# A change to a kernel

A Trainium2 kernel in Tile. Each change is traced through the code before it is run; then its result is given, and at the end why.

## The inputs

From the reference program:

~~~python
kernel_name = 'mk_macaron_d1_jaxref_r2_50e679'
~~~

The reference program's inputs, by name, type and shape:

~~~text
L0_attn_x: float32 [4, 4096, 512]
L0_attn_qkv_w: float32 [1536, 512]
L0_attn_qkv_b: float32 [1536]
L0_attn_rpb: float32 [16, 25]
L0_attn_proj_w: float32 [512, 512]
L0_attn_proj_b: float32 [512]
L0_ffn_weight: float32 [512, 512]
L0_ffn_bias: float32 [512]
~~~

## The kernel

This version passes the check below. Parts that the changes do not touch are left out, as marked.

~~~python
from contextlib import ExitStack
import concourse.bass as bass
import concourse.tile as tile
from concourse import mybir
from concourse.masks import make_identity
from concourse._compat import with_exitstack
F32 = mybir.dt.float32
F16 = mybir.dt.float16
BF16 = mybir.dt.bfloat16
I32 = mybir.dt.int32
F8 = mybir.dt.float8e4
AF = mybir.ActivationFunctionType
ALU = mybir.AluOpType
AX = mybir.AxisListType
PSUM = bass.MemoryType.PSUM
DRAM = bass.MemoryType.DRAM
P = 128
HEADS = 16
NK = 13
NS = NK // 2
QN = 30
KN = QN + NK - 1
QR = 32
KV = 3 * KN
GROUP = 4
GT = GROUP * P
MAXB = 18
PSB = 6
RING = 8 * P
QB = 32
Q_MAX = 7.5
Q_EPS = 1e-30
LN_EPS = 1e-5
F8_SCALE = 64.0
BELOW_ONE = 1.0 - 2.0 ** -24
MASKED = -1e38
XS = 4.0
PS = 1024.0
QO, KO, VO, PO, FO = 0, 512, 1024, 1536, 2048
# ... lines 40 to 52 left out
):
    nc = tc.nc
    n_batch, length, dim = x.shape
    xf = x.rearrange("b l c -> (b l) c")
    of = out.rearrange("b l c -> (b l) c")
    KC = dim // P
    D = dim // HEADS
    NB = dim // QB
    NREL = 2 * NK - 1
    NT = n_batch * length // P
    NG = length // GT
    QSCALE = D ** -0.5
    assert D == QB == 32 and KC == 4 and rpb.shape == (HEADS, NREL) and length % GT == 0
    const = ctx.enter_context(tc.tile_pool(name="const", bufs=1))
    dram = ctx.enter_context(tc.tile_pool(name="dram", bufs=2, space=DRAM))
    ps_m = ctx.enter_context(tc.tile_pool(name="ps_m", bufs=3, space=PSUM))
    ps_s = ctx.enter_context(tc.tile_pool(name="ps_s", bufs=1, space=PSUM))
    ps_v = ctx.enter_context(tc.tile_pool(name="ps_v", bufs=1, space=PSUM))
    xp = ctx.enter_context(tc.tile_pool(name="xp", bufs=23))
    yp = ctx.enter_context(tc.tile_pool(name="yp", bufs=1))
    sm = ctx.enter_context(tc.tile_pool(name="sm", bufs=2))
    q8p = ctx.enter_context(tc.tile_pool(name="q8p", bufs=1))
    hlp = ctx.enter_context(tc.tile_pool(name="hlp", bufs=1))
    xtp = ctx.enter_context(tc.tile_pool(name="xtp", bufs=3))
    x2p = ctx.enter_context(tc.tile_pool(name="x2p", bufs=2))
    vtp = ctx.enter_context(tc.tile_pool(name="vtp", bufs=2))
    ident = const.tile([P, P], F32, name="ident")
    make_identity(nc, ident)
    nudge = const.tile([P, 1], F32, name="nudge")
    nc.gpsimd.memset(nudge, -(2.0 ** -28) * (1 + 2.0 ** -10))
    least = const.tile([P, 2 * NB], F32, name="least")
    nc.vector.memset(least, F8_SCALE * XS * Q_EPS)
    p_scale = const.tile([P, MAXB], F32, name="p_scale")
    nc.vector.memset(p_scale, PS)
    minus_half = const.tile([P, 2], F32, name="minus_half")
    nc.gpsimd.memset(minus_half, -0.5)
    wt = const.tile([P, 2, KC, 5 * dim], F16, name="wt")
    half_ffn_b = const.tile([P, dim], F32, name="half_ffn_b")
    after_b = const.tile([P, dim], F32, name="after_b")
    qk_b = const.tile([P, 2, KC], F32, name="qk_b")
    coef = const.tile([P, 4], F32, name="coef")
    cf, cp, alpha = coef[:, 0:1], coef[:, 1:2], coef[:, 2:3]
    table = const.tile([P, 3, KC, KN], F32, name="table")
    halo = const.tile([P, KC, 2, 2, KN], F16, name="halo")
    def bc(t, n):
        return t.unsqueeze(2).to_broadcast([t.shape[0], t.shape[1], n])
    def blocks(t):
        return t.rearrange("p (n q) -> p n q", q=QB)
    def product(pm, lhs, rhs):
        n = 0
        for a, b in ((0, 1), (1, 0), (0, 0)):
            for c in range(KC):
                nc.tensor.matmul(
                    pm, lhs(a, c), rhs(b, c), start=(n == 0), stop=(n == 3 * KC - 1)
                )
                n += 1
    slots = {}
    def begin(slot, stage, rank=5):
        slots.setdefault(slot, []).append((rank, stage))
    def run_slot(slot):
        for _, stage in sorted(slots.pop(slot, ()), key=lambda e: e[0]):
            for n, rank in stage:
                begin(slot + n, stage, rank)
                break
    xs, ys = {}, {}
    def load(t):
        xs[t] = xp.tile([P, dim], F32, tag="x", name=f"x{t}")
        nc.sync.dma_start(out=xs[t], in_=xf[t * P : (t + 1) * P, :])
    def statistics(t, which, mv):
        st = sm.tile([P, 6], F32, tag=f"st{which}", name=f"st{which}_{t}")
        nc.vector.bn_stats(st, xs[t])
        nc.vector.bn_aggr(mv, st)
    def factors(t, which, mv, n=1):
        rs = sm.tile([P, n], F32, tag=f"rs{which}{n}", name=f"rs{which}_{t}")
        nc.gpsimd.tensor_scalar(
            rs, mv[:, :n, 1], XS ** -2, LN_EPS * XS ** -2, ALU.mult, ALU.add
        )
        nc.gpsimd.tensor_tensor(rs, rs, minus_half[:, :n], ALU.pow)
        nb = sm.tile([P, n], F32, tag=f"nb{which}{n}", name=f"nb{which}_{t}")
        if n == 1:
            nc.gpsimd.tensor_scalar(nb, mv[:, 0, 0:1], rs, -1.0, ALU.mult, ALU.mult)
        else:
            nc.gpsimd.tensor_tensor(nb, mv[:, :n, 0], rs, ALU.mult)
            nc.gpsimd.tensor_scalar(nb, nb, -1.0, None, ALU.mult)
        return rs, nb
    def high(y, hl):
        nc.scalar.copy(hl[:, :, 0, :], y)
    def low(y, hl, dst):
        nc.vector.tensor_tensor(hl[:, :, 1, :], y, hl[:, :, 0, :], ALU.subtract)
        nc.sync.dma_start_transpose(out=dst, in_=hl.rearrange("p u s k -> p (u s k)"))
    together = {}
    def enlist(slot, t, which):
        together.setdefault(slot, ([], []))[0].append((t, which))
    def moments(slot, t, which):
        tiles, mv = together[slot]
        if not mv:
            mv.append(sm.tile([P, 2, 2], F32, tag="mv", bufs=4, name=f"mv{slot}"))
        statistics(t, which, mv[0][:, tiles.index((t, which)), :])
    def quantised_norms(slot):
        tiles, mv = together.pop(slot)
        n = len(tiles)
        rs, nb = factors(slot, "q", mv[0], n)
        yield 1, 1
        spare = tiles[0][0] >= NT - GROUP - 1
        if spare:
            y = xp.tile([P, dim], F32, tag="x", name=f"yq{slot}").unsqueeze(1)
        else:
            y = yp.tile([P, 2, dim], F32, tag="yq", bufs=2, name=f"yq{slot}")[:, :n]
        for u, (t, _) in enumerate(tiles):
            nc.scalar.activation(
                y[:, u], xs[t], AF.Identity, bias=nb[:, u : u + 1], scale=rs[:, u : u + 1]
            )
        yield 1, 1
        yb = y.rearrange("p u (n q) -> p (u n) q", q=QB)
        sc = sm.tile([P, 2 * NB], F32, tag="sc", bufs=4, name=f"sc{slot}")[:, : n * NB]
        nc.vector.tensor_reduce(sc, yb, AX.X, ALU.max, apply_absolute_value=True)
        nc.vector.scalar_tensor_tensor(
            sc, sc, F8_SCALE / Q_MAX, least[:, : n * NB], ALU.mult, ALU.max
        )
        r = sm.tile([P, 2 * NB], F32, tag="r", bufs=4, name=f"r{slot}")[:, : n * NB]
        nc.vector.reciprocal(r, sc)
        yield 1, 1
        nc.gpsimd.tensor_tensor(yb, yb, bc(r, QB), ALU.mult)
        yield 1, 1
        q8 = q8p.tile([P, 2, dim], F8, tag="q8", name=f"q8_{slot}")[:, :n]
        nc.scalar.activation(q8, y, AF.Identity, bias=nudge, saturate=False)
        yield 1, 3
        nc.gpsimd.tensor_tensor(
            yb, q8.rearrange("p u (n q) -> p (u n) q", q=QB), bc(sc, QB), ALU.mult
        )
        yield 1, 3
        if spare:
            hl = xp.tile([P, dim], F32, tag="x", name=f"hlq{slot}").bitcast(F16)
            hl = hl.rearrange("p (u s k) -> p u s k", u=1, s=2)
        else:
            hl = hlp.tile([P, 2, 2, dim], F16, tag="hlq", name=f"hlq{slot}")[:, :n]
        high(y, hl)
        yield 1, 1
        if tiles[0][0] in HELD and tiles[0][1] == "n3":
            xT = xp.tile([P, dim], F32, tag="x", name=f"xT{slot}").bitcast(F16)
            xT = xT.rearrange("p (u s c q) -> p u s c q", u=1, s=2, c=KC)
        else:
            xT = xtp.tile([P, 2, 2, KC, P], F16, tag="xT", name=f"xT{slot}")
        low(y, hl, xT[:, :n].rearrange("p u s c q -> p (u s c) q"))
        for u, (t, _) in enumerate(tiles):
            ys[t] = xT[:, u]
    def ffn(t, which):
        xT = ys.pop(t)
        pm = ps_m.tile([P, dim], F32, tag="mm", name=f"pm{which}_{t}")
        product(
            pm, lambda s, c: xT[:, s, c, :], lambda s, c: wt[:, s, c, FO : FO + dim]
        )
        yield 1, 8
        nc.vector.scalar_tensor_tensor(xs[t], pm, cf, xs[t], ALU.mult, ALU.add)
    def first_half(t):
        yield from ffn(t, "f1")
        yield 1, 2
        mv = sm.tile([P, 1, 2], F32, tag="mvn2", name=f"mvn2_{t}")
        statistics(t, "n2", mv[:, 0, :])
        yield 1, 2
        rs, nb = factors(t, "n2", mv)
        yield 1, 2
        y = yp.tile([P, 1, dim], F32, tag="yn2", bufs=1, name=f"yn2_{t}")
        nc.scalar.activation(y[:, 0], xs[t], AF.Identity, bias=nb, scale=rs)
        hl = hlp.tile([P, 1, 2, dim], F16, tag="hln2", name=f"hln2_{t}")
        high(y, hl)
        yield 2, 2
        g, i = divmod(t, GROUP)
        if i == 0:
            x2[g] = x2p.tile([P, 2, KC, GROUP, P], F16, tag="x2", name=f"x2_{g}")
        low(y, hl, x2[g][:, :, :, i, :].rearrange("p s c q -> p (s c) q"))
    x2 = {}
    v_dram = {}
    def values(t):
        g, i = divmod(t, GROUP)
        b, in_batch = divmod(t * P, length)
        if in_batch == 0:
            v_dram[b] = dram.tile([2, length, dim], F16, tag="vd", name=f"vd{b}")
        xg = x2[g]
        pm = ps_m.tile([P, dim], F32, tag="mm", name=f"pmv_{t}")
        product(pm, lambda s, c: xg[:, s, c, i, :], lambda s, c: wt[:, s, c, VO : VO + dim])
        yield 1, 7
        vt = vtp.tile([P, 2, dim], F16, tag="vt", name=f"vt{t}")
        nc.scalar.copy(vt[:, 0, :], pm)
        nc.vector.tensor_tensor(vt[:, 1, :], pm, vt[:, 0, :], ALU.subtract)
        nc.sync.dma_start(
            out=v_dram[b][:, in_batch : in_batch + P, :].rearrange("s l c -> l s c"), in_=vt
        )
    n_blocks = -(-length // QN)
    def span(j):
        q0 = min(j * QN, length - QN)
        return q0, min(max(q0 - NS, 0), length - KN)
    def kind(j):
        return 1 if j == 0 else 2 if j == n_blocks - 1 else 0
    def late(j):
        return QR - QN if j == n_blocks - 1 else 0
# ... lines 249 to 251 left out
        first = done
# ... lines 253 to 259 left out
    def item_of(m):
        g, c = divmod(m, KC)
        return g // NG, g % NG, c
    def project_qk(m):
        b, g, c = item_of(m)
        xg = x2[b * NG + g]
        t = qkp.tile([P, 2, 2, KN + GT], F16, tag="qk", name=f"qk{m}")
        qk[m] = t
        pms = []
        def project(s):
            pm = ps_m.tile([P, GT], F32, tag="mm", name=f"pmqk{s}_{m}")
            pms.append(pm)
            o = (QO, KO)[s] + c * P
            product(
                pm,
                lambda a, kc: wt[:, a, kc, o : o + P],
                lambda a, kc: xg[:, a, kc].rearrange("p i q -> p (i q)"),
            )
        def put_high(s):
            bias = qk_b[:, s, c : c + 1]
            nc.scalar.activation(t[:, s, 0, KN:], pms[s], AF.Identity, bias=bias)
        def put_low(s):
            bias = qk_b[:, s, c : c + 1]
            nc.vector.scalar_tensor_tensor(
                t[:, s, 1, KN:], pms[s], bias, t[:, s, 0, KN:], ALU.add, ALU.subtract
            )
# ... lines 286 to 301 left out
    def load_stack(b, g, pair):
        j0, j1 = group_blocks[g]
        st = vsp.tile([P, MAXB, 2 * P], F16, tag="vs", name=f"vs{b}_{g}_{pair}")
# ... lines 305 to 322 left out
    def softmax(m):
# ... lines 324 to 327 left out
        ps = ps_s.tile([P, 3, 2, 256], F32, tag="s", name=f"ps{m}")
# ... lines 329 to 340 left out
        def pieces(i, e):
            while i < e:
                u, w = divmod(i, PSB)
                whole = max((e - i) // PSB, 1) if w == 0 else 1
                f = min(e, (u + whole) * PSB)
                yield slice(u, u + whole), slice(w, w + (f - i) // whole)
                i = f
        yield 1, 9
        sf = sfp.tile([P, MAXB, KN], F32, tag="sf", name=f"sf{m}")
        s4 = sf.rearrange("p (u w) k -> p u w k", w=PSB)
        p4 = ps[:, :, :, : PSB * KN].rearrange("p u a (w k) -> p a u w k", k=KN)
        first = 1 if kind(j0) == 1 else 0
# ... lines 353 to 363 left out
        top = sm.tile([P, MAXB], F32, tag="top", name=f"top{m}")
# ... lines 365 to 368 left out
        nc.scalar.activation(s, s, AF.Exp, scale=alpha)
        yield 1, 4
        total = sm.tile([P, MAXB], F32, tag="total", name=f"total{m}")
# ... lines 372 to 383 left out
        pT = ptp.tile([P, MAXB, P], F16, tag="pT", name=f"pT{m}")
        nc.sync.dma_start_transpose(out=pT[:, :n, :], in_=p[:, :n, :].rearrange("p n k -> p (n k)"))
        probs[m] = pT
    def attend(m):
# ... lines 388 to 394 left out
        pv = ps_v.tile([P, 2, 512], F32, tag="v", name=f"pv{m}")
# ... lines 396 to 435 left out
    def project_out(t, slot):
        r = t * P % RING
        pm = ps_m.tile([P, dim], F32, tag="mm", name=f"pmo_{t}")
        product(
            pm, lambda s, c: ring[:, s, c, r : r + P], lambda s, c: wt[:, s, c, PO : PO + dim]
        )
        yield 1, 8
        nc.vector.scalar_tensor_tensor(xs[t], pm, cp, xs[t], ALU.mult, ALU.add)
        moments(slot, t, "n3")
    def second_half(t):
        yield from ffn(t, "f2")
        nc.sync.dma_start(out=of[t * P : (t + 1) * P, :], in_=xs.pop(t))
    EARLY = 3
    STEP = 7
    F1, V, QK, SC, PV, OUT, F2 = 5, 2 * STEP + 6, 5 * STEP + 3, 6 * STEP, 8 * STEP + 3, 13 * STEP + 2, 12
    SOON = 5
    def n1_slot(t):
        if t < EARLY:
            return t - 10
        return t * STEP - 10 if t >= SOON else 4 * (t - EARLY) + 1
    def first_slot(t):
        return t * STEP + F1 if t >= SOON else 3 * t + F1
    def add_bias(t, b):
        nc.gpsimd.tensor_tensor(xs[t], xs[t], b, ALU.add)
    def one(f, *args):
        f(*args)
        return
        yield
    HELD = range(NT - 15, NT - 7)
    LAST = NT - GROUP - 1
    def out_slot(t):
        i = t - LAST
        if i >= 0:
            return (n_items - 1) * STEP + PV + 3 + 2 * i
        if i >= 1 - GROUP:
            return LAST * STEP + PV + 21 + 4 * i
        return t * STEP + OUT
    def second_slot(t):
        i = t - LAST
        if t in HELD:
            return (n_items - 1) * STEP + PV - (16, 13, 10, 6, 5, 4, 3, 2)[t - HELD[0]]
        if i in (-2, -1):
            return out_slot(NT - 1) + 3 + i
        return out_slot(t) + F2
    for t in range(NT):
        k = t * STEP
        begin(k - 18 if t >= SOON else first_slot(0) - 23 + t, one(load, t), 0)
        enlist(n1_slot(t), t, "n1")
        if not 0 < t < EARLY:
            begin(n1_slot(t) - 1, one(moments, n1_slot(t), t, "n1"), 1)
        begin(first_slot(t), first_half(t))
        begin(first_slot(t) + (V - F1 if t >= SOON else 8), values(t))
        begin(first_slot(t), one(add_bias, t, half_ffn_b), 8)
        at = out_slot(t)
        begin(at - 5, one(add_bias, t, after_b), 8)
        enlist(at + 2, t, "n3")
        begin(at, project_out(t, at + 2))
        begin(at + 6 if t < LAST else second_slot(t) - 2, one(add_bias, t, half_ffn_b), 8)
        begin(second_slot(t), second_half(t))
    for slot in together:
# ... lines 496 to 507 left out
    with tc.tile_pool(name="setup", bufs=1) as sp, tc.tile_pool(name="scratch", bufs=2) as scr:
        fw = sp.tile([P, KC, dim], F32, name="fw")
        b12 = sp.tile([3 * KC, P], F32, name="b12")
        rp = sp.tile([HEADS, NREL + 2 * (QR - 1)], F32, name="rp")
        for o in range(KC):
            nc.sync.dma_start(out=fw[:, o, :], in_=ffn_w[o * P : (o + 1) * P, :])
        nc.scalar.dma_start(out=half_ffn_b, in_=ffn_b.partition_broadcast(P))
        nc.scalar.dma_start(out=after_b, in_=proj_b.partition_broadcast(P))
        nc.scalar.dma_start(out=b12, in_=qkv_b.rearrange("(c p) -> c p", p=P))
        nc.gpsimd.memset(rp, 0.0)
        nc.scalar.dma_start(out=rp[:, QR - 1 : QR - 1 + NREL], in_=rpb)
        ctx.enter_context(tc.manual_schedule())
        rows = {}
        sq = sp.tile([P, 5 * KC], F32, name="sq")
        chunks = (8, 9, 10, 11, 0, 4, 1, 5, 2, 6, 3, 7, 12, 13, 14, 15)
        def load_rows(o):
            w, i = (qkv_w, o) if o < 3 * KC else (proj_w, o - 3 * KC)
            rows[o] = xp.tile([P, dim], F32, tag="x", name=f"rows{o}")
            nc.sync.dma_start(out=rows[o], in_=w[i * P : (i + 1) * P, :])
        def square(o):
            src = fw[:, o - 4 * KC, :] if o >= 4 * KC else rows[o]
            junk = scr.tile([P, dim], BF16, tag="junk", name=f"junk{o}")
            nc.scalar.activation(junk, src, AF.Square, accum_out=sq[:, o : o + 1])
        for o in range(4 * KC, 5 * KC):
            square(o)
        top5 = sp.tile([P, 5], F32, name="top5")
        up = sp.tile([P, 5], F32, name="up")
        down = sp.tile([P, 5], F32, name="down")
        def powers(lo, hi):
            w = hi - lo
            nc.vector.tensor_reduce(
                top5[:, lo:hi], sq[:, lo * KC : hi * KC].rearrange("p (m c) -> p m c", c=KC),
                AX.X, ALU.max,
            )
            ptn = ps_m.tile([P, 512], F32, tag="mm", name=f"ptn{lo}")
            nc.tensor.transpose(ptn[:w, :P], top5[:, lo:hi], ident)
            ones_w = sp.tile([w, P], F32, name=f"ones{lo}")
            nc.gpsimd.memset(ones_w, 1.0)
            yield 1, 9
            most = sp.tile([w, 1], F32, name=f"most{lo}")
            nc.vector.tensor_reduce(most, ptn[:w, :P], AX.X, ALU.max)
            diag = sp.tile([w, w], F32, name=f"diag{lo}")
            nc.vector.tensor_scalar(diag, ident[:w, :w], most, 2.0, ALU.mult, ALU.mult)
            pb = ps_m.tile([P, 512], F32, tag="mm", name=f"pb{lo}")
            nc.tensor.matmul(pb[:, :w], ones_w, diag, start=True, stop=True)
            yield 1, 9
            e = sp.tile([P, w], I32, name=f"e{lo}")
            nc.vector.tensor_copy(e.bitcast(F32), pb[:, :w])
            nc.vector.tensor_scalar(e, e, 23, None, ALU.logical_shift_right)
            nc.vector.tensor_scalar(e, e, 131, None, ALU.add)
            nc.vector.tensor_scalar(e, e, 1, None, ALU.logical_shift_right)
            nc.vector.tensor_scalar(e, e, 97, None, ALU.max)
            u, d = up[:, lo:hi].bitcast(I32), down[:, lo:hi].bitcast(I32)
            nc.vector.tensor_scalar(u, e, -1, 264, ALU.mult, ALU.add)
            nc.vector.tensor_scalar(u, u, 23, None, ALU.logical_shift_left)
            nc.vector.tensor_scalar(d, e, -10, None, ALU.add)
            nc.vector.tensor_scalar(d, d, 23, None, ALU.logical_shift_left)
        def put_weights(o, hl):
            return nc.sync.dma_start_transpose(
                out=wt.rearrange("p s c o -> p (s c) o")[:, :, o * P : (o + 1) * P],
                in_=hl.rearrange("p s k -> p (s k)"),
            )
        def small(name):
            return sp.tile([P, KC * NB], F32, name=name)
        w_abs, w_sc, w_hi, w_lo, w_r = (
            small(s) for s in ("w_abs", "w_sc", "w_hi", "w_lo", "w_r")
        )
        def split_scale():
            nc.vector.tensor_scalar(
                w_hi.bitcast(I32), w_sc.bitcast(I32), -4096, None, ALU.bitwise_and
            )
            nc.vector.tensor_tensor(w_lo, w_sc, w_hi, ALU.subtract)
        for o in range(KC):
            nc.vector.tensor_reduce(
                w_abs[:, o * NB : (o + 1) * NB], blocks(fw[:, o, :]), AX.X, ALU.max,
                apply_absolute_value=True,
            )
        first = min(slots)
        for slot in range(first, n1_slot(1)):
            run_slot(slot)
        for o in chunks:
            load_rows(o)
        ffn_power = powers(4, 5)
        next(ffn_power)
        nc.scalar.activation(half_ffn_b, half_ffn_b, AF.Copy, scale=0.5)
        norms = {t: quantised_norms(n1_slot(t)) for t in range(EARLY)}
        def step(g, n=1):
            for _ in range(n):
                next(g, None)
        step(norms[0])
        nc.vector.tensor_scalar(w_sc, w_abs, 1.0 / Q_MAX, None, ALU.mult)
        split_scale()
        next(ffn_power)
        ptb = ps_m.tile([P, 512], F32, tag="mm", name="ptb")
        nc.tensor.transpose(ptb[:, : 3 * KC], b12, ident[: 3 * KC, : 3 * KC])
        bT = sp.tile([P, 3 * KC], F32, name="bT")
        nc.vector.tensor_copy(bT, ptb[:, : 3 * KC])
        b2 = sp.tile([P, 3 * KC], F32, name="b2")
        nc.vector.scalar_tensor_tensor(b2, bT, 2.0 ** -8, bT, ALU.mult, ALU.mult)
        step(norms[0])
        nc.vector.scalar_tensor_tensor(w_abs, w_hi, -Q_MAX, w_abs, ALU.mult, ALU.add)
        nc.vector.scalar_tensor_tensor(w_abs, w_lo, -Q_MAX, w_abs, ALU.mult, ALU.add)
        nc.vector.scalar_tensor_tensor(w_sc, w_abs, 1.0 / Q_MAX, w_sc, ALU.mult, ALU.add)
        nc.vector.tensor_scalar(w_sc, w_sc, Q_EPS, None, ALU.max)
        nc.vector.reciprocal(w_r, w_sc)
        split_scale()
        step(norms[0])
        for _ in ffn_power:
            pass
        w_back = small("w_back")
        nc.vector.tensor_scalar(w_back, w_sc, up[:, 4:5], F8_SCALE, ALU.mult, ALU.mult)
        nc.vector.tensor_scalar(cf, down[:, 4:5], 0.5 / XS, None, ALU.mult)
        def large(name, o, dt=F32):
            return scr.tile([P, NB, QB], dt, tag=name, name=f"{name}{o}")
        def quantise(o):
            fwb = blocks(fw[:, o, :])
            def per(t):
                return bc(t[:, o * NB : (o + 1) * NB], QB)
            qh, q0, u = large("wqh_", o, F16), large("wq0_", o), large("wu_", o)
            nc.vector.tensor_tensor(qh, fwb, per(w_r), ALU.mult)
            yield
            for b in (w_hi, w_lo):
                nc.vector.tensor_tensor(u, qh, per(b), ALU.mult)
                yield
                nc.vector.tensor_tensor(fwb, fwb, u, ALU.subtract)
                yield
            nc.vector.tensor_tensor(q0, fwb, per(w_r), ALU.mult)
            yield
            nc.vector.tensor_tensor(q0, q0, qh, ALU.add)
            yield
            q0f = q0.rearrange("p n q -> p (n q)")
            nc.vector.scalar_tensor_tensor(q0f, q0f, BELOW_ONE, q0f, ALU.mult, ALU.min)
            yield
            qi = q0f.bitcast(I32)
            nc.vector.tensor_scalar(qi, qi, 1, None, ALU.bitwise_or)
            w8 = large("w8_", o, F8)
            nc.scalar.activation(
                w8.rearrange("p n q -> p (n q)"), q0f, AF.Copy, scale=1.0 / F8_SCALE,
                saturate=False,
            )
            yield
            nc.vector.tensor_tensor(fwb, w8, per(w_back), ALU.mult)
            hl = scr.tile([P, 2, dim], F16, tag="whl", bufs=4, name=f"whlf{o}")
            nc.scalar.copy(hl[:, 0, :], fw[:, o, :])
            yield
            nc.vector.tensor_tensor(hl[:, 1, :], fw[:, o, :], hl[:, 0, :], ALU.subtract)
            put_weights(4 * KC + o, hl)
        ready = [quantise(o) for o in range(KC)]
        def both(o, n):
            for _ in range(n):
                step(ready[o])
                step(ready[o + 1])
        step(norms[0])
        both(0, 4)
        step(norms[0])
        for o in chunks[:4]:
            square(o)
        moments(n1_slot(1), 1, "n1")
        both(0, 2)
        step(norms[0])
        step(norms[1], 2)
        both(0, 3)
        step(norms[0])
        moments(n1_slot(2), 2, "n1")
        both(0, 1)
        for o in chunks[4:8]:
            square(o)
        step(norms[0])
        both(2, 2)
        both(0, 1)
        for o in chunks[8:12]:
            square(o)
        step(norms[1], 2)
        both(2, 2)
        step(norms[1])
        step(norms[2], 2)
        both(2, 2)
        step(norms[1])
        for o in chunks[12:]:
            square(o)
        both(2, 3)
        step(norms[2])
        both(2, 1)
        step(norms[1])
        both(2, 1)
        step(norms[1])
        step(norms[2], 5)
        nc.vector.tensor_tensor(sq[:, : 3 * KC], sq[:, : 3 * KC], b2, ALU.add)
        def put_scaled(o):
            s = up[:, o // KC : o // KC + 1]
            hl = scr.tile([P, 2, dim], F16, tag="whl", bufs=4, name=f"whl{o}")
            nc.scalar.activation(hl[:, 0, :], rows[o], AF.Copy, scale=s)
            yield 1, 9
            nc.vector.scalar_tensor_tensor(
                hl[:, 1, :], rows[o], s, hl[:, 0, :], ALU.mult, ALU.subtract
            )
            put_weights(o, hl)
        su, sd = up, down
        tab = sp.tile([P, 1], F32, name="tab")
        vb = sp.tile([P, KC], F32, name="vb")
        def scales():
            yield from powers(0, 4)
            nc.vector.tensor_scalar(cp, sd[:, 2:3], sd[:, 3:4], 1.0 / XS, ALU.mult, ALU.mult)
            nc.vector.tensor_scalar(
                alpha, sd[:, 0:1], sd[:, 1:2], QSCALE * XS ** -2, ALU.mult, ALU.mult
            )
            nc.vector.tensor_scalar(
                tab, su[:, 0:1], su[:, 1:2], XS ** 2 / QSCALE, ALU.mult, ALU.mult
            )
            for s in (0, 1):
                nc.vector.tensor_scalar(
                    qk_b[:, s, :], bT[:, s * KC : (s + 1) * KC], su[:, s : s + 1], XS,
                    ALU.mult, ALU.mult,
                )
            nc.vector.tensor_scalar(
                vb, bT[:, 2 * KC :], su[:, 2:3], XS, ALU.mult, ALU.mult
            )
        def attention_bias():
            vbx = sp.tile([P, 2, KC, P], F16, name="vbx")
            nc.scalar.copy(vbx[:, 0], bc(vb, P))
            nc.vector.tensor_tensor(vbx[:, 1], bc(vb, P), vbx[:, 0], ALU.subtract)
            yield 3, 9
            pmb = ps_m.tile([P, dim], F32, tag="mm", name="pmb")
            product(pmb, lambda s, c: vbx[:, s, c, :], lambda s, c: wt[:, s, c, PO : PO + dim])
            yield 1, 9
            nc.vector.scalar_tensor_tensor(after_b, pmb, cp, after_b, ALU.mult, ALU.add)
        W = NREL + 2 * (QR - 1)
        rd = dram.tile([HEADS, QR, W], F32, tag="rd", name="rd")
        nc.sync.dma_start(out=rd, in_=rp.unsqueeze(1).to_broadcast([HEADS, QR, W]))
        shifted = sp.tile([P, KC, KN + NK - 1], F32, name="shifted")
# ... lines 738 to 745 left out
        mask = sp.tile([QR, 3, KN], F32, name="mask")
        nc.gpsimd.memset(mask, 0.0)
        def keep(k, lo, hi, base, key, query):
            nc.gpsimd.affine_select(
                mask[:, k, lo:hi], mask[:, k, lo:hi], pattern=[[key, hi - lo]],
                compare_op=ALU.is_ge, fill=MASKED, base=base + key * lo, channel_multiplier=query,
            )
# ... lines 753 to 759 left out
        masks = sp.tile([P, 3, KN], F32, name="masks")
        for h in range(4):
            nc.sync.dma_start(out=masks[h * QR : (h + 1) * QR], in_=mask)
        def put_table():
            for k, at in enumerate((NS, NK - 1, skip)):
                nc.vector.scalar_tensor_tensor(
                    table[:, k], shifted[:, :, at : at + KN], tab[:P],
                    masks[:, k : k + 1, :].to_broadcast([P, KC, KN]), ALU.mult, ALU.add,
                )
        begin(0, scales(), 9)
        for slot, o in zip((3, 4, 5, 6, 12, 15, 18, 20, 22, 24, 26, 28, 29, 30, 31, 32), chunks):
            begin(slot, put_scaled(o), 9)
        begin(33, attention_bias(), 9)
        begin(26, one(put_table), 9)
        slot = first
        while slot < QK:
            run_slot(slot)
            slot += 1
    att = ctx.enter_context(tc.tile_pool(name="att", bufs=1))
    qkp = ctx.enter_context(tc.tile_pool(name="qkp", bufs=2))
    sfp = ctx.enter_context(tc.tile_pool(name="sfp", bufs=2))
    ptp = ctx.enter_context(tc.tile_pool(name="ptp", bufs=2))
    vsp = ctx.enter_context(tc.tile_pool(name="vsp", bufs=2))
    ring = att.tile([P, 2, KC, RING], F16, name="ring")
    p_tile = att.tile([P, MAXB, P], F16, name="p")
# ... lines 785 to 788 left out
_INS = [
# ... lines 790 to 792 left out
def kernel(**inputs):
# ... lines 794 to 798 left out
    for name in _INS:
        a = _np.ascontiguousarray(inputs[name])
        arrays[f"in_{name}_dram"] = a
        args.append(
            nc.dram_tensor(
# ... lines 804 to 807 left out
    args.append(nc.dram_tensor("out_dram", shape, F32, kind="ExternalOutput").ap())
# ... lines 809 to 813 left out
~~~

## The check

Each version is built for the chip and then run in the instruction-level simulator with its race detector on. The run must end, and the outputs must be finite and agree with the reference within bounds. A version can fail by a data race, a semaphore race, a deadlock, NaN or inf, wrong values, a read of memory that it has not written, or a refusal by the build. The simulator fills memory that was never written with NaN and refuses most reads of bytes that still belong to an earlier tile. Tile gives a tile its slot at its first write; tiles of one tag take their slots in the order in which the code first writes them, while other ready work may be reordered; a deadlock over slots is found when the kernel is built.

## Change 1, to the kernel above

~~~diff
--- before.py
+++ after.py
@@ -151,6 +151,7 @@
     def quantised_norms(slot):
         tiles, mv = together.pop(slot)
         n = len(tiles)
+        mult = nc.vector if slot in N1[:2] else nc.gpsimd
         rs, nb = factors(slot, "q", mv[0], n)
         yield 1, 1
         spare = tiles[0][0] >= NT - GROUP - 1
@@ -172,16 +173,16 @@
         r = sm.tile([P, 2 * NB], F32, tag="r", bufs=4, name=f"r{slot}")[:, : n * NB]
         nc.vector.reciprocal(r, sc)
         yield 1, 1
-        nc.gpsimd.tensor_tensor(yb, yb, bc(r, QB), ALU.mult)
+        mult.tensor_tensor(yb, yb, bc(r, QB), ALU.mult)
         yield 1, 1
         q8 = q8p.tile([P, 2, dim], F8, tag="q8", name=f"q8_{slot}")[:, :n]
         nc.scalar.activation(q8, y, AF.Identity, bias=nudge, saturate=False)
         yield 1, 3
-        nc.gpsimd.tensor_tensor(
+        mult.tensor_tensor(
             yb, q8.rearrange("p u (n q) -> p (u n) q", q=QB), bc(sc, QB), ALU.mult
         )
         yield 1, 3
-        if spare:
+        if spare or slot in (N1[1], N1[4]):
             hl = xp.tile([P, dim], F32, tag="x", name=f"hlq{slot}").bitcast(F16)
             hl = hl.rearrange("p (u s k) -> p u s k", u=1, s=2)
         else:
@@ -196,25 +197,43 @@
         low(y, hl, xT[:, :n].rearrange("p u s c q -> p (u s c) q"))
         for u, (t, _) in enumerate(tiles):
             ys[t] = xT[:, u]
-    def ffn(t, which):
+    begun = {}
+    def begin_ffn(t):
+        xT, n = ys[t], dim // 2
+        pm = ps_m.tile([P, dim], F32, tag="mm", name=f"pmf1_{t}")
+        product(pm[:, :n], lambda s, c: xT[:, s, c, :], lambda s, c: wt[:, s, c, FO : FO + n])
+        begun[t] = pm, n
+    def ffn(t, which, wait=1):
         xT = ys.pop(t)
-        pm = ps_m.tile([P, dim], F32, tag="mm", name=f"pm{which}_{t}")
+        if which == "f1" and t in begun:
+            pm, n = begun.pop(t)
+        else:
+            pm, n = ps_m.tile([P, dim], F32, tag="mm", name=f"pm{which}_{t}"), 0
         product(
-            pm, lambda s, c: xT[:, s, c, :], lambda s, c: wt[:, s, c, FO : FO + dim]
+            pm[:, n:], lambda s, c: xT[:, s, c, :], lambda s, c: wt[:, s, c, FO + n : FO + dim]
         )
-        yield 1, 8
+        yield wait, 8
         nc.vector.scalar_tensor_tensor(xs[t], pm, cf, xs[t], ALU.mult, ALU.add)
     def first_half(t):
-        yield from ffn(t, "f1")
-        yield 1, 2
+        soon = t < SOON
+        yield from ffn(t, "f1", (2 if t in begun else 3) if soon else 1)
+        if not soon:
+            yield 1, 2
         mv = sm.tile([P, 1, 2], F32, tag="mvn2", name=f"mvn2_{t}")
         statistics(t, "n2", mv[:, 0, :])
-        yield 1, 2
+        if not soon:
+            yield 1, 2
         rs, nb = factors(t, "n2", mv)
-        yield 1, 2
-        y = yp.tile([P, 1, dim], F32, tag="yn2", bufs=1, name=f"yn2_{t}")
+        yield 3 if soon else 1, 2
+        spare = soon and t % 2 == 1
+        if spare:
+            y = xp.tile([P, 1, dim], F32, tag="x", name=f"yn2_{t}")
+            hl = xp.tile([P, 1, dim], F32, tag="x", name=f"hln2_{t}").bitcast(F16)
+            hl = hl.rearrange("p u (s k) -> p u s k", s=2)
+        else:
+            y = yp.tile([P, 1, dim], F32, tag="yn2", bufs=1, name=f"yn2_{t}")
+            hl = hlp.tile([P, 1, 2, dim], F16, tag="hln2", name=f"hln2_{t}")
         nc.scalar.activation(y[:, 0], xs[t], AF.Identity, bias=nb, scale=rs)
-        hl = hlp.tile([P, 1, 2, dim], F16, tag="hln2", name=f"hln2_{t}")
         high(y, hl)
         yield 2, 2
         g, i = divmod(t, GROUP)
@@ -448,13 +467,12 @@
     EARLY = 3
     STEP = 7
     F1, V, QK, SC, PV, OUT, F2 = 5, 2 * STEP + 6, 5 * STEP + 3, 6 * STEP, 8 * STEP + 3, 13 * STEP + 2, 12
-    SOON = 5
+    N1, FIRST, VALUES = (-3, -2, -1, 6, 9, 17), (5, 6, 11, 20, 23, 30), (17, 21, 25, 33)
+    SOON = len(FIRST)
     def n1_slot(t):
-        if t < EARLY:
-            return t - 10
-        return t * STEP - 10 if t >= SOON else 4 * (t - EARLY) + 1
+        return N1[t] if t < SOON else t * STEP - 10
     def first_slot(t):
-        return t * STEP + F1 if t >= SOON else 3 * t + F1
+        return FIRST[t] if t < SOON else t * STEP + F1
     def add_bias(t, b):
         nc.gpsimd.tensor_tensor(xs[t], xs[t], b, ALU.add)
     def one(f, *args):
@@ -479,12 +497,13 @@
         return out_slot(t) + F2
     for t in range(NT):
         k = t * STEP
-        begin(k - 18 if t >= SOON else first_slot(0) - 23 + t, one(load, t), 0)
+        if t >= SOON - 1:
+            begin(max(k - 18, 5) if t >= SOON else 5, one(load, t), 0)
         enlist(n1_slot(t), t, "n1")
-        if not 0 < t < EARLY:
+        if t >= EARLY:
             begin(n1_slot(t) - 1, one(moments, n1_slot(t), t, "n1"), 1)
         begin(first_slot(t), first_half(t))
-        begin(first_slot(t) + (V - F1 if t >= SOON else 8), values(t))
+        begin(VALUES[t] if t < len(VALUES) else k + V, values(t))
         begin(first_slot(t), one(add_bias, t, half_ffn_b), 8)
         at = out_slot(t)
         begin(at - 5, one(add_bias, t, after_b), 8)
@@ -517,22 +536,25 @@
         nc.gpsimd.memset(rp, 0.0)
         nc.scalar.dma_start(out=rp[:, QR - 1 : QR - 1 + NREL], in_=rpb)
         ctx.enter_context(tc.manual_schedule())
+        def run(g, n=1):
+            for _ in range(n):
+                next(g, None)
         rows = {}
         sq = sp.tile([P, 5 * KC], F32, name="sq")
         chunks = (8, 9, 10, 11, 0, 4, 1, 5, 2, 6, 3, 7, 12, 13, 14, 15)
+        early = chunks[:6]
         def load_rows(o):
             w, i = (qkv_w, o) if o < 3 * KC else (proj_w, o - 3 * KC)
             rows[o] = xp.tile([P, dim], F32, tag="x", name=f"rows{o}")
             nc.sync.dma_start(out=rows[o], in_=w[i * P : (i + 1) * P, :])
-        def square(o):
-            src = fw[:, o - 4 * KC, :] if o >= 4 * KC else rows[o]
-            junk = scr.tile([P, dim], BF16, tag="junk", name=f"junk{o}")
-            nc.scalar.activation(junk, src, AF.Square, accum_out=sq[:, o : o + 1])
-        for o in range(4 * KC, 5 * KC):
-            square(o)
+        def squares(*which):
+            for o in which:
+                src = fw[:, o - 4 * KC, :] if o >= 4 * KC else rows[o]
+                junk = scr.tile([P, dim], BF16, tag="junk", name=f"junk{o}")
+                nc.scalar.activation(junk, src, AF.Square, accum_out=sq[:, o : o + 1])
         top5 = sp.tile([P, 5], F32, name="top5")
-        up = sp.tile([P, 5], F32, name="up")
-        down = sp.tile([P, 5], F32, name="down")
+        up = const.tile([P, 5], F32, name="up")
+        down = const.tile([P, 5], F32, name="down")
         def powers(lo, hi):
             w = hi - lo
             nc.vector.tensor_reduce(
@@ -543,25 +565,34 @@
             nc.tensor.transpose(ptn[:w, :P], top5[:, lo:hi], ident)
             ones_w = sp.tile([w, P], F32, name=f"ones{lo}")
             nc.gpsimd.memset(ones_w, 1.0)
-            yield 1, 9
+            yield
             most = sp.tile([w, 1], F32, name=f"most{lo}")
             nc.vector.tensor_reduce(most, ptn[:w, :P], AX.X, ALU.max)
+            yield
             diag = sp.tile([w, w], F32, name=f"diag{lo}")
             nc.vector.tensor_scalar(diag, ident[:w, :w], most, 2.0, ALU.mult, ALU.mult)
             pb = ps_m.tile([P, 512], F32, tag="mm", name=f"pb{lo}")
             nc.tensor.matmul(pb[:, :w], ones_w, diag, start=True, stop=True)
-            yield 1, 9
+            yield
             e = sp.tile([P, w], I32, name=f"e{lo}")
+            u, d = up[:, lo:hi].bitcast(I32), down[:, lo:hi].bitcast(I32)
             nc.vector.tensor_copy(e.bitcast(F32), pb[:, :w])
-            nc.vector.tensor_scalar(e, e, 23, None, ALU.logical_shift_right)
-            nc.vector.tensor_scalar(e, e, 131, None, ALU.add)
-            nc.vector.tensor_scalar(e, e, 1, None, ALU.logical_shift_right)
-            nc.vector.tensor_scalar(e, e, 97, None, ALU.max)
-            u, d = up[:, lo:hi].bitcast(I32), down[:, lo:hi].bitcast(I32)
-            nc.vector.tensor_scalar(u, e, -1, 264, ALU.mult, ALU.add)
-            nc.vector.tensor_scalar(u, u, 23, None, ALU.logical_shift_left)
-            nc.vector.tensor_scalar(d, e, -10, None, ALU.add)
-            nc.vector.tensor_scalar(d, d, 23, None, ALU.logical_shift_left)
+            yield
+            for dst, src, a, b, op0, op1 in (
+                (e, e, 23, None, ALU.logical_shift_right, None),
+                (e, e, 131, None, ALU.add, None),
+                (e, e, 1, None, ALU.logical_shift_right, None),
+                (e, e, 97, None, ALU.max, None),
+                (u, e, -1, 264, ALU.mult, ALU.add),
+                (d, e, -10, None, ALU.add, None),
+                (u, u, 23, None, ALU.logical_shift_left, None),
+                (d, d, 23, None, ALU.logical_shift_left, None),
+            ):
+                if op1 is None:
+                    nc.vector.tensor_scalar(dst, src, a, b, op0)
+                else:
+                    nc.vector.tensor_scalar(dst, src, a, b, op0, op1)
+                yield
         def put_weights(o, hl):
             return nc.sync.dma_start_transpose(
                 out=wt.rearrange("p s c o -> p (s c) o")[:, :, o * P : (o + 1) * P],
@@ -569,54 +600,59 @@
             )
         def small(name):
             return sp.tile([P, KC * NB], F32, name=name)
-        w_abs, w_sc, w_hi, w_lo, w_r = (
-            small(s) for s in ("w_abs", "w_sc", "w_hi", "w_lo", "w_r")
+        w_abs, w_sc, w_hi, w_lo, w_r, w_back = (
+            small(s) for s in ("w_abs", "w_sc", "w_hi", "w_lo", "w_r", "w_back")
         )
-        def split_scale():
-            nc.vector.tensor_scalar(
-                w_hi.bitcast(I32), w_sc.bitcast(I32), -4096, None, ALU.bitwise_and
-            )
-            nc.vector.tensor_tensor(w_lo, w_sc, w_hi, ALU.subtract)
-        for o in range(KC):
+        def largest(o):
             nc.vector.tensor_reduce(
                 w_abs[:, o * NB : (o + 1) * NB], blocks(fw[:, o, :]), AX.X, ALU.max,
                 apply_absolute_value=True,
             )
-        first = min(slots)
-        for slot in range(first, n1_slot(1)):
-            run_slot(slot)
-        for o in chunks:
-            load_rows(o)
-        ffn_power = powers(4, 5)
-        next(ffn_power)
-        nc.scalar.activation(half_ffn_b, half_ffn_b, AF.Copy, scale=0.5)
-        norms = {t: quantised_norms(n1_slot(t)) for t in range(EARLY)}
-        def step(g, n=1):
-            for _ in range(n):
-                next(g, None)
-        step(norms[0])
-        nc.vector.tensor_scalar(w_sc, w_abs, 1.0 / Q_MAX, None, ALU.mult)
-        split_scale()
-        next(ffn_power)
-        ptb = ps_m.tile([P, 512], F32, tag="mm", name="ptb")
-        nc.tensor.transpose(ptb[:, : 3 * KC], b12, ident[: 3 * KC, : 3 * KC])
+        def w_scales(o):
+            a, s, h, l, r = (t[:, o * NB : (o + 2) * NB] for t in (w_abs, w_sc, w_hi, w_lo, w_r))
+            def split():
+                nc.vector.tensor_scalar(
+                    h.bitcast(I32), s.bitcast(I32), -4096, None, ALU.bitwise_and
+                )
+                yield
+                nc.vector.tensor_tensor(l, s, h, ALU.subtract)
+                yield
+            nc.vector.tensor_scalar(s, a, 1.0 / Q_MAX, None, ALU.mult)
+            yield
+            yield from split()
+            nc.vector.scalar_tensor_tensor(a, h, -Q_MAX, a, ALU.mult, ALU.add)
+            yield
+            nc.vector.scalar_tensor_tensor(a, l, -Q_MAX, a, ALU.mult, ALU.add)
+            yield
+            nc.vector.scalar_tensor_tensor(s, a, 1.0 / Q_MAX, s, ALU.mult, ALU.add)
+            yield
+            nc.vector.tensor_scalar(s, s, Q_EPS, None, ALU.max)
+            yield
+            nc.vector.reciprocal(r, s)
+            yield
+            yield from split()
         bT = sp.tile([P, 3 * KC], F32, name="bT")
-        nc.vector.tensor_copy(bT, ptb[:, : 3 * KC])
         b2 = sp.tile([P, 3 * KC], F32, name="b2")
-        nc.vector.scalar_tensor_tensor(b2, bT, 2.0 ** -8, bT, ALU.mult, ALU.mult)
-        step(norms[0])
-        nc.vector.scalar_tensor_tensor(w_abs, w_hi, -Q_MAX, w_abs, ALU.mult, ALU.add)
-        nc.vector.scalar_tensor_tensor(w_abs, w_lo, -Q_MAX, w_abs, ALU.mult, ALU.add)
-        nc.vector.scalar_tensor_tensor(w_sc, w_abs, 1.0 / Q_MAX, w_sc, ALU.mult, ALU.add)
-        nc.vector.tensor_scalar(w_sc, w_sc, Q_EPS, None, ALU.max)
-        nc.vector.reciprocal(w_r, w_sc)
-        split_scale()
-        step(norms[0])
-        for _ in ffn_power:
-            pass
-        w_back = small("w_back")
-        nc.vector.tensor_scalar(w_back, w_sc, up[:, 4:5], F8_SCALE, ALU.mult, ALU.mult)
-        nc.vector.tensor_scalar(cf, down[:, 4:5], 0.5 / XS, None, ALU.mult)
+        def between():
+            yield from ffn_power
+            nc.vector.tensor_scalar(
+                w_back[:, : 2 * NB], w_sc[:, : 2 * NB], up[:, 4:5], F8_SCALE, ALU.mult, ALU.mult
+            )
+            yield
+            nc.vector.tensor_scalar(cf, down[:, 4:5], 0.5 / XS, None, ALU.mult)
+            yield
+            yield from scales23
+            nc.vector.tensor_scalar(
+                w_back[:, 2 * NB :], w_sc[:, 2 * NB :], up[:, 4:5], F8_SCALE, ALU.mult, ALU.mult
+            )
+            yield
+            ptb = ps_m.tile([P, 512], F32, tag="mm", name="ptb")
+            nc.tensor.transpose(ptb[:, : 3 * KC], b12, ident[: 3 * KC, : 3 * KC])
+            yield
+            nc.vector.tensor_copy(bT, ptb[:, : 3 * KC])
+            yield
+            nc.vector.scalar_tensor_tensor(b2, bT, 2.0 ** -8, bT, ALU.mult, ALU.mult)
+            yield
         def large(name, o, dt=F32):
             return scr.tile([P, NB, QB], dt, tag=name, name=f"{name}{o}")
         def quantise(o):
@@ -647,90 +683,36 @@
             )
             yield
             nc.vector.tensor_tensor(fwb, w8, per(w_back), ALU.mult)
-            hl = scr.tile([P, 2, dim], F16, tag="whl", bufs=4, name=f"whlf{o}")
-            nc.scalar.copy(hl[:, 0, :], fw[:, o, :])
-            yield
-            nc.vector.tensor_tensor(hl[:, 1, :], fw[:, o, :], hl[:, 0, :], ALU.subtract)
-            put_weights(4 * KC + o, hl)
+            if o < 2:
+                pt = ps_m.tile([P, KC, P], F32, tag="mm", name=f"ptw{o}")
+            elif o == 2:
+                pt = ps_s.tile([P, 3, 2, 256], F32, tag="s", name=f"ptw{o}")
+                pt = pt[:, 0].rearrange("p a (c q) -> p (a c) q", q=P)
+            else:
+                pt = ps_v.tile([P, 2, 512], F32, tag="v", name=f"ptw{o}")
+                pt = pt[:, 0].rearrange("p (c q) -> p c q", q=P)
+            for c in range(KC):
+                nc.tensor.transpose(pt[:, c, :], fw[:, o, c * P : (c + 1) * P], ident)
+            h, l = (wt[:, s, :, FO + o * P : FO + (o + 1) * P] for s in (0, 1))
+            nc.scalar.copy(h, pt)
+            yield
+            nc.vector.tensor_tensor(l, pt, h, ALU.subtract)
+            yield
         ready = [quantise(o) for o in range(KC)]
-        def both(o, n):
+        def both(o, n=1):
             for _ in range(n):
-                step(ready[o])
-                step(ready[o + 1])
-        step(norms[0])
-        both(0, 4)
-        step(norms[0])
-        for o in chunks[:4]:
-            square(o)
-        moments(n1_slot(1), 1, "n1")
-        both(0, 2)
-        step(norms[0])
-        step(norms[1], 2)
-        both(0, 3)
-        step(norms[0])
-        moments(n1_slot(2), 2, "n1")
-        both(0, 1)
-        for o in chunks[4:8]:
-            square(o)
-        step(norms[0])
-        both(2, 2)
-        both(0, 1)
-        for o in chunks[8:12]:
-            square(o)
-        step(norms[1], 2)
-        both(2, 2)
-        step(norms[1])
-        step(norms[2], 2)
-        both(2, 2)
-        step(norms[1])
-        for o in chunks[12:]:
-            square(o)
-        both(2, 3)
-        step(norms[2])
-        both(2, 1)
-        step(norms[1])
-        both(2, 1)
-        step(norms[1])
-        step(norms[2], 5)
-        nc.vector.tensor_tensor(sq[:, : 3 * KC], sq[:, : 3 * KC], b2, ALU.add)
-        def put_scaled(o):
-            s = up[:, o // KC : o // KC + 1]
-            hl = scr.tile([P, 2, dim], F16, tag="whl", bufs=4, name=f"whl{o}")
-            nc.scalar.activation(hl[:, 0, :], rows[o], AF.Copy, scale=s)
-            yield 1, 9
-            nc.vector.scalar_tensor_tensor(
-                hl[:, 1, :], rows[o], s, hl[:, 0, :], ALU.mult, ALU.subtract
-            )
-            put_weights(o, hl)
-        su, sd = up, down
-        tab = sp.tile([P, 1], F32, name="tab")
-        vb = sp.tile([P, KC], F32, name="vb")
-        def scales():
-            yield from powers(0, 4)
-            nc.vector.tensor_scalar(cp, sd[:, 2:3], sd[:, 3:4], 1.0 / XS, ALU.mult, ALU.mult)
-            nc.vector.tensor_scalar(
-                alpha, sd[:, 0:1], sd[:, 1:2], QSCALE * XS ** -2, ALU.mult, ALU.mult
-            )
-            nc.vector.tensor_scalar(
-                tab, su[:, 0:1], su[:, 1:2], XS ** 2 / QSCALE, ALU.mult, ALU.mult
-            )
-            for s in (0, 1):
-                nc.vector.tensor_scalar(
-                    qk_b[:, s, :], bT[:, s * KC : (s + 1) * KC], su[:, s : s + 1], XS,
-                    ALU.mult, ALU.mult,
-                )
-            nc.vector.tensor_scalar(
-                vb, bT[:, 2 * KC :], su[:, 2:3], XS, ALU.mult, ALU.mult
-            )
-        def attention_bias():
-            vbx = sp.tile([P, 2, KC, P], F16, name="vbx")
-            nc.scalar.copy(vbx[:, 0], bc(vb, P))
-            nc.vector.tensor_tensor(vbx[:, 1], bc(vb, P), vbx[:, 0], ALU.subtract)
-            yield 3, 9
-            pmb = ps_m.tile([P, dim], F32, tag="mm", name="pmb")
-            product(pmb, lambda s, c: vbx[:, s, c, :], lambda s, c: wt[:, s, c, PO : PO + dim])
-            yield 1, 9
-            nc.vector.scalar_tensor_tensor(after_b, pmb, cp, after_b, ALU.mult, ALU.add)
+                run(ready[o])
+                run(small_ones)
+                run(ready[o + 1])
+                run(small_ones)
+        norms = {t: quantised_norms(n1_slot(t)) for t in range(EARLY)}
+        load(0)
+        load(1)
+        load(2)
+        for o in chunks:
+            load_rows(o)
+        load(3)
+        load(4)
         W = NREL + 2 * (QR - 1)
         rd = dram.tile([HEADS, QR, W], F32, tag="rd", name="rd")
         nc.sync.dma_start(out=rd, in_=rp.unsqueeze(1).to_broadcast([HEADS, QR, W]))
@@ -760,18 +742,138 @@
         masks = sp.tile([P, 3, KN], F32, name="masks")
         for h in range(4):
             nc.sync.dma_start(out=masks[h * QR : (h + 1) * QR], in_=mask)
+        scales01, scales23 = w_scales(0), w_scales(2)
+        ffn_power = powers(4, 5)
+        small_ones = between()
+        squares(*range(4 * KC, 5 * KC))
+        nc.scalar.activation(half_ffn_b, half_ffn_b, AF.Copy, scale=0.5)
+        largest(0)
+        largest(1)
+        run(scales01)
+        largest(2)
+        run(scales01, 2)
+        largest(3)
+        run(scales01)
+        moments(n1_slot(0), 0, "n1")
+        run(norms[0], 2)
+        run(scales01)
+        run(small_ones)
+        run(scales01, 3)
+        run(small_ones)
+        run(scales01, 2)
+        both(0, 2)
+        squares(*chunks[:4])
+        run(norms[0])
+        both(0, 2)
+        run(norms[0])
+        both(0)
+        moments(n1_slot(1), 1, "n1")
+        run(norms[1])
+        both(0, 2)
+        run(norms[1])
+        run(norms[0])
+        squares(*chunks[4:6])
+        both(0)
+        run(norms[0])
+        both(0)
+        run(norms[0])
+        for _ in scales23:
+            pass
+        both(2)
+        both(0)
+        run(norms[1])
+        run(norms[0])
+        squares(*chunks[6:8])
+        both(2)
+        both(0)
+        both(2)
+        run(norms[1])
+        both(2)
+        run(norms[1])
+        squares(*chunks[8:11])
+        both(2)
+        run(norms[1])
+        both(2)
+        begin_ffn(0)
+        moments(n1_slot(2), 2, "n1")
+        run(norms[2])
+        run(norms[1])
+        squares(*chunks[11:14])
+        both(2)
+        run(norms[2])
+        run(norms[1])
+        begin_ffn(1)
+        squares(*chunks[14:])
+        both(2)
+        both(2)
+        run(norms[2])
+        both(2)
+        nc.vector.tensor_tensor(sq[:, : 3 * KC], sq[:, : 3 * KC], b2, ALU.add)
+        qkv_powers = powers(0, 4)
+        run(qkv_powers)
+        run(norms[2], 2)
+        run(qkv_powers)
+        both(2)
+        for _ in small_ones:
+            pass
+        def put_scaled(o):
+            s = up[:, o // KC : o // KC + 1]
+            if o in early:
+                hl = scr.tile([P, 2, dim], F16, tag="whl", bufs=4, name=f"whl{o}")
+            else:
+                hl = xp.tile([P, dim], F32, tag="x", name=f"whl{o}").bitcast(F16)
+                hl = hl.rearrange("p (s k) -> p s k", s=2)
+            nc.scalar.activation(hl[:, 0, :], rows[o], AF.Copy, scale=s)
+            yield 1, 9
+            nc.vector.scalar_tensor_tensor(
+                hl[:, 1, :], rows[o], s, hl[:, 0, :], ALU.mult, ALU.subtract
+            )
+            put_weights(o, hl)
+        su, sd = up, down
+        tab = sp.tile([P, 1], F32, name="tab")
+        vb = const.tile([P, KC], F32, name="vb")
+        def scales():
+            for _ in qkv_powers:
+                pass
+            yield 1, 4
+            nc.vector.tensor_scalar(cp, sd[:, 2:3], sd[:, 3:4], 1.0 / XS, ALU.mult, ALU.mult)
+            nc.vector.tensor_scalar(
+                alpha, sd[:, 0:1], sd[:, 1:2], QSCALE * XS ** -2, ALU.mult, ALU.mult
+            )
+            nc.vector.tensor_scalar(
+                tab, su[:, 0:1], su[:, 1:2], XS ** 2 / QSCALE, ALU.mult, ALU.mult
+            )
+            for s in (0, 1):
+                nc.vector.tensor_scalar(
+                    qk_b[:, s, :], bT[:, s * KC : (s + 1) * KC], su[:, s : s + 1], XS,
+                    ALU.mult, ALU.mult,
+                )
+            nc.vector.tensor_scalar(
+                vb, bT[:, 2 * KC :], su[:, 2:3], XS, ALU.mult, ALU.mult
+            )
+        def attention_bias():
+            vbx = xp.tile([P, dim], F32, tag="x", name="vbx").bitcast(F16)
+            vbx = vbx.rearrange("p (s c q) -> p s c q", s=2, c=KC)
+            nc.scalar.copy(vbx[:, 0], bc(vb, P))
+            nc.vector.tensor_tensor(vbx[:, 1], bc(vb, P), vbx[:, 0], ALU.subtract)
+            yield 3, 9
+            pmb = ps_m.tile([P, dim], F32, tag="mm", name="pmb")
+            product(pmb, lambda s, c: vbx[:, s, c, :], lambda s, c: wt[:, s, c, PO : PO + dim])
+            yield 1, 9
+            nc.vector.scalar_tensor_tensor(after_b, pmb, cp, after_b, ALU.mult, ALU.add)
         def put_table():
             for k, at in enumerate((NS, NK - 1, skip)):
                 nc.vector.scalar_tensor_tensor(
                     table[:, k], shifted[:, :, at : at + KN], tab[:P],
                     masks[:, k : k + 1, :].to_broadcast([P, KC, KN]), ALU.mult, ALU.add,
                 )
-        begin(0, scales(), 9)
-        for slot, o in zip((3, 4, 5, 6, 12, 15, 18, 20, 22, 24, 26, 28, 29, 30, 31, 32), chunks):
+        begin(5, scales(), 0)
+        begin(6, norms[2], 1)
+        for slot, o in zip((6, 7, 8, 9, 15, 18, 32, 34, 42, 44, 49, 51, 56, 60, 64, 67), chunks):
             begin(slot, put_scaled(o), 9)
-        begin(33, attention_bias(), 9)
-        begin(26, one(put_table), 9)
-        slot = first
+        begin(70, attention_bias(), 9)
+        begin(31, one(put_table), 9)
+        slot = min(slots)
         while slot < QK:
             run_slot(slot)
             slot += 1
~~~

### Trace

**1. Hunks in order.**
- `quantised_norms`: `mult` picks the engine. `hl` comes from `xp` tag "x" for slots `N1[1]`, `N1[4]`.
- `begin_ffn`/`ffn`: the FFN product is split in two column halves of one "mm" bank. `first_half` gets new waits, and odd t < SOON takes `y` and `hl` from "x".
- Slot tables `N1`, `FIRST`, `VALUES`; `SOON = 6`. Loads 0 to 4 become direct.
- `squares` takes several chunks. `up`, `down`, `vb` move to `const`. `powers` gets finer yields.
- `w_scales`, `between` replace the inline scale code.
- `quantise` transposes on TensorE into "mm", "s", "v" instead of by DMA.
- A new hand interleave. `put_scaled` late chunks and `vbx` go to "x"; their slots run to 70.

**2. Is each weight scale written before its use?** `w_scales` has 10 yields. `scales01` is run 1+2+1+1+3+2 = 10, so `w_r`, `w_hi`, `w_lo` for o = 0, 1 exist before the first `both(0, 2)`. `largest(0)` and `largest(1)` precede its first run. `small_ones` has 2 runs, then 2 per `both`. `powers(4, 5)` takes 12 yields, `w_back[:, : 2 * NB]` is the 13th and `cf` the 14th. Seven calls of `both(0)` bring the count to 16, before the tenth reads `w_back`. Closed.

**3. Can `scales23` break when driven from two places?** After nine `both(0)` calls the count is 20, so six of its ten yields are consumed inside `between`. `for _ in scales23: pass` finishes the suspended generator; the next `yield from` ends at once. The next run writes `w_back[:, 2 * NB :]`, followed by `ptb`, `bT`, `b2`. All precede the tenth `both(2)` and the add of `b2` to `sq`. Order holds.

**4. Does `quantise` finish?** It yields 11 times. `both(0)` calls: 2+2+1+2+1+1+1+1 = 11. `both(2)` calls: 1, then 2, 3, 4, 5, 6 before `begin_ffn(0)`, then 7, 8, 9, 10, 11. So wt columns FO..FO+256 are complete before `begin_ffn(0)`, and FO+256..FO+512 before slot 5. The scratch tags have two buffers: `wqh_` of o = 0 is last read at its seventh segment, and `both(2)` starts after the ninth.

**5. Is the transposed layout the same?** The old DMA put `hl[p, s*512 + c*128 + q]` at `wt[q, s, c, 2048 + o*128 + p]`. Now `pt[q, c, p] = fw[p, o, c*128 + q]`, and `h, l` address `wt[:, s, :, FO + o * P : ...]`. These are equal. For o = 2, `pt[:, 0]` of [P, 3, 2, 256] is 512 fp32, one bank; for o = 3 likewise. The PSUM total is 3 + 3 + 2 = 8 banks. Input, identity and output of the transpose are all F32. The copy and the subtract read PSUM from ScalarE and VectorE, with only one PSUM tensor input in the subtract.

**6. Does the second half of an FFN group spoil the first?** The second `product` starts on `pm[:, n:]` in the same bank. The Trainium skill's PSUM page says a `first_mm` clears written bits over the bank and leaves data. The first half is already finished with its stop, so nothing accumulates there again. Data survives.

**7. Norm generators.** There are eight segments; the last sets `ys`. `norms[0]`: 2, 3, 4, 5, 6, 7, 8 before `begin_ffn(0)`. `norms[1]`: 8 just before `begin_ffn(1)`. `norms[2]`: 1, 2, 3, then 5; slots 6, 7, 8 finish it, and `FIRST[2]` is 11. Each `moments` precedes the first run that pops `together`. For t = 3, 4, 5 `ys` is ready at 13, 16, 24 against 20, 23, 30.

**8. Could PSUM tag "mm" deadlock?** `pmf1_0` and `pmf1_1` hold two of three slots until slots 7 and 8. `ptn0` takes the third; `most` frees it before `pb0`, and the copy into `e` frees that in slot 5. The next "mm" writer is t = 2 at slot 11. Were the slots a strict ring, `pb0` would meet `pmf1_0`, but slots come from a free pool. No cycle.

**9. Tag "x", 23 slots.** x0..x2, 16 rows, x3, x4 make 21; `hlq-2` makes 22 and is released by its transpose; x5 at slot 5 leaves 22 live. Rows free at 7, 8, 9, 10, giving 18. Slot 11 adds `yn2_1` and `hln2_1`: 20. Slot 15 adds one `hl`: 19. Slot 26: 7 + 10 + 2 = 19. Slot 32: 8 + 10 + 1. Slot 36: 8 + 8 + 2. Slot 66: 13 + 2 at most. It never reaches 23 unfreed.

**10. Single-buffer tags.** `q8` is written at the fifth segment and read at the sixth: `norms[1]` reads before `norms[2]` writes, and `norms[2]` reads at slot 6 while t = 3 writes at 10. `yq` (2): `norms[2]` takes its slot when `norms[0]` has ended. `hln2` and `yn2`: t = 0 over 10 to 12, t = 2 over 17 to 19, t = 4 over 29 to 31. `rsn21` (2): t = 0 and t = 1 hold both at 8 to 10, and t = 2 comes at 14. All drain in program order.

**11. Tiles used after the setup pools close at slot 38.** Late `put_scaled` reads `rows` in `xp` and `up` in `const`; the scratch branch ends at slot 19. `attention_bias` at 70 reads `vb` in `const` and `vbx` in `xp`. `bT` and `tab` are used at 6 and 31.

**12. Weights against consumers.** Values at 17 needs chunks 8..11, done at 10. Items at 38, 45, 52, 59 need pairs done at 19, 35, 45, 52. The bias product at 73 follows 68, and `after_b` is first added at 88. `x2` of t = 3 is written at 28 for values at 33 and item 0 at 38. `values(4)` at 48 is the steady formula.

**13. Space.** `const` grows by three 32-byte entries, 96 bytes. The main phase in bytes: const 49376, xp 47104, yp 10240, q8p 1024, hlp 6144, xtp 12288, x2p 16384, vtp 4096, ring and p 20992, qkp 8896, sfp 6080, ptp 9216, vsp 18432, together 210272. Printed `sm` tags add 192 + 128 + 64 + 384 + 1024 + 384 = 2176, giving 212448 of about 212,800. The parts of softmax and attend left out may hold more tags, so the margin of a few hundred bytes is not proven; the printed lines show no excess.

**14. Weighing.** No printed access is unordered or unwritten. The riskiest new access is `begin_ffn(0)` reading half of `wt` before the other half exists, closed by the eleventh `both(0)`. Residual doubt lies in the tight SBUF total and in the unseen condition under `for slot in together:`. The forecast is that the version passes.

Verdict before the run: it passes the check (chance of passing: 77 in 100).

### Result

The version passed the check.

## Why change 1 passed

A near version read memory that it had not written, or went out of bounds:

~~~text
RuntimeError: Attempt to read data for sbuf tensor w_r_141 (id: 29) accessed memory that's uninitialized
~~~

From that version to this one:

~~~diff
--- before.py
+++ after.py
@@ -778,7 +778,7 @@
         both(0)
         run(norms[0])
-        both(2)
         for _ in scales23:
             pass
+        both(2)
         both(0)
         run(norms[1])
~~~

The tightest point is the first read of the scales for blocks 2 and 3. `quantise(2)` opens with `nc.vector.tensor_tensor(qh, fwb, per(w_r), ALU.mult)`, and the columns of `w_r` that it reads are written only by `nc.vector.reciprocal(r, s)` in `scales23`.

Before that point `small_ones` has advanced 2 + 9 × 2 = 20 times. Twelve yields belong to `powers(4, 5)`, one to `w_back` and one to `cf`, so six of the ten of `scales23` are done. The reciprocal is the eighth. `for _ in scales23: pass` issues the last four, and only then comes the first `both(2)`.

In the near version `both(2)` stood before that loop. `run(ready[o])` comes first in `both`, so VectorE was given the read of `w_r` while nothing had written those columns. The message names `w_r_141` as uninitialized, which fits exactly. Columns for blocks 0 and 1 were complete, since the ten runs of `scales01` precede `both(0, 2)`.

The deciding rule comes from the code and the message: a tile read is ordered only behind writes already issued, and the simulator refuses most reads of unwritten bytes. In the kernel before the change, one inline `nc.vector.reciprocal(w_r, w_sc)` covered all columns before any `quantise` began. What the near version would give on a chip was not run.

The trace in hindsight. The forecast was right. Step 3 decided it: 20 advances, six of ten yields of `scales23` used, the rest issued by the loop. It did not spell out that the eighth yield carries `w_r` for blocks 2 and 3, or that the first `both(2)` reads it; it followed `w_back` and `b2` instead, and step 14 named `begin_ffn(0)` as riskiest. Step 9 counted tag "x" only to slot 66, so its "never" was untraced beyond that. Steps 7 and 12 rest partly on left-out lines that start the remaining norms and items. Step 13's sum, 212448 against about 212,800, leaves a few hundred bytes; the pass settles that the unseen tags fit, and that the condition under `for slot in together:` does no harm in the simulator.

To carry over. When straight-line setup is split into hand-stepped generators, count the yields of each producer up to the consumer's first read, column range by column range, and find the line that drains the remainder.
